# A change to a kernel

A Trainium2 kernel in raw Bass. Each change is traced through the code before it is run; then its result is given, and at the end why.

## The inputs

From the reference program:

~~~python
kernel_name = 'mk_xattn_ffn_d2_seqx_r8_52d185'
~~~

The reference program's inputs, by name, type and shape:

~~~text
x: float32 [4, 256, 256]
ctx_512: float32 [4, 256, 64]
mask_SxS2_bk1: bool [256, 256]
mask_BxS2_bf0: bool [4, 256]
L0_xattn_Wq: float32 [2048, 256]
L0_xattn_w_kc_q: float32 [16, 128, 192]
L0_xattn_w_kc_kv: float32 [16, 128, 64]
L0_xattn_W_qr: float32 [16, 192, 64]
L0_xattn_W_kr: float32 [16, 64, 64]
L0_xattn_Wo: float32 [256, 2048]
L0_ffn_w_fc: float32 [1024, 256]
L0_ffn_w_proj: float32 [256, 1024]
L1_xattn_Wq: float32 [64, 64]
L1_xattn_bq: float32 [64]
L1_xattn_Wk: float32 [64, 64]
L1_xattn_bk: float32 [64]
L1_ffn_w_router: float32 [256]
L1_ffn_b_router: float32 []
L1_ffn_norm1_w: float32 [256]
L1_ffn_wv: float32 [256, 256]
L1_ffn_bv: float32 [256]
L1_ffn_wo: float32 [256, 256]
L1_ffn_norm2_w: float32 [256]
L1_ffn_w_gate: float32 [256, 704]
L1_ffn_w_up: float32 [256, 704]
L1_ffn_w_down: float32 [704, 256]
~~~

## The kernel

This version passes the check below. Parts that the changes do not touch are left out, as marked.

~~~python
from contextlib import ExitStack
import concourse.bass as bass
from concourse import mybir
ALU = mybir.AluOpType
ACT = mybir.ActivationFunctionType
AX = mybir.AxisListType.X
F32 = mybir.dt.float32
F32R = mybir.dt.float32r
BF16 = mybir.dt.bfloat16
U16 = mybir.dt.uint16
U8 = mybir.dt.uint8
ABSMAX = bass.bass_isa.ReduceOp.absmax
P = 128
B, S, D = 4, 256, 256
TOK = B * S
NT = TOK // P
DK = D // P
H, K, DC, DCQ, R = 16, 128, 64, 192, 64
PAIRS = H // 2
RT = 2 * DCQ // P
CH = 512
FF0 = 4 * D
FT0 = FF0 // P
# ... lines 24 to 26 left out
FP8_MAX = 448.0
# ... lines 28 to 43 left out
A_ID = 0
# ... lines 45 to 55 left out
def build(nc, x, ctx_t, ctx_n, blob, const_a, const_b, wq1_t, wk1_t, attn_mask, key_mask,
          w_fc_t, w_proj_t, small, w_router, wv_t, wo, w_gate, w_up, w_down, out):
    with ExitStack() as ctx:
        def sb(name, shape, dt=F32):
            return ctx.enter_context(nc.sbuf_tensor(name, shape, dt))
        def sem(name):
            return ctx.enter_context(nc.semaphore(name))
        xs = sb("xs", [P, NT, D])
        xn = sb("xn", [P, NT, D])
# ... lines 65 to 81 left out
        wfc8 = sb("wfc8", [P, DK, FF0], BF16)
        wpr8 = sb("wpr8", [P, FT0, D], BF16)
        bf_m = sb("bf_m", [P, 2, TOK], BF16)
        ident16 = sb("ident16", [P, P], BF16)
        stats = sb("stats", [P, NT, 6])
        mv = sb("mv", [P, NT, 2])
# ... lines 88 to 90 left out
        rstd = sb("rstd", [P, NT])
        r1 = sb("r1", [P, NT])
        r2 = sb("r2", [P, NT])
        ssq = sb("ssq", [P, NT])
        score = sb("score", [P, NT])
        c_m = sb("c_m", [P, NT])
# ... lines 97 to 109 stand in the diff
            def part(name, shape, dt=F32R):
                return loop_only.enter_context(nc.sbuf_tensor(name, shape, dt))
            xnT = [part(f"xnT{i}", [P, DK, TOK]) for i in range(2)]
            w1 = [[part(f"w1_{j}_{i}", [P, DK, 2 * DCQ]) for i in range(2)] for j in range(2)]
            wqk = [[part(f"wqk_{j}_{i}", [P, 2, RT * P]) for i in range(2)] for j in range(2)]
            qcs = [[part(f"qcs_{j}_{i}", [P, 2, CH]) for i in range(2)] for j in range(RING)]
            uT = [[part(f"uT_{j}_{i}", [P, CH]) for i in range(2)] for j in range(2)]
            kvT = [part(f"kvT{i}", [P, TOK]) for i in range(2)]
            rot = part("rot", [P, 2, CH], F32)
            wtmp = part("wtmp", [P, RT * P], F32)
        wd = sb("wd", [P, FT1, D])
        wvs = sb("wvs", [P, DK, D])
        wos = sb("wos", [P, DK, D])
# ... lines 123 to 130 left out
        tailT = sb("tailT", [P, DK, TOK])
        tail_all = sb("tail_all", [P, 2 * 2 * RT * CH])
        tails = [tail_all[:, i * 2 * RT * CH:(i + 1) * 2 * RT * CH].rearrange("p (a r s) -> p a r s", a=2, r=RT)
                 for i in range(2)]
        big = cT
        relu = big[:, :, :]
        wst = xn[:].rearrange("p t d -> p (t d)")
        wst2 = ctxT[:].rearrange("p a t -> p (a t)")
        t16 = tail_all[:].bitcast(BF16)
# ... lines 140 to 145 stand in the diff
        wu = blobs[:, DK * FF1:2 * DK * FF1].rearrange("p (a b) -> p a b", a=DK)
        wvo = cb[:, 0:DK * D].rearrange("p (a b) -> p a b", a=DK)
        bvo = cb[:, DK * D:(DK + 1) * D]
        bvb = cb[:, (DK + 1) * D:(DK + 1) * D + DK * P].rearrange("p (a b) -> p a b", a=DK)
        bank = [ctx.enter_context(nc.psum_tensor(f"bank{i}", [P, 512], F32)) for i in range(8)]
        pq, pu, pT, pV, pC, pW = bank[0], bank[2], bank[4], bank[5], bank[6], bank[7]
        pS = [bank[1], bank[3]]
        def fold_bank(f, i):
            return bank[i] if f == 0 and i < 4 else pW
        d_x, d_ca, d_cb, d_ctx, d_small, d_mask = (sem(n) for n in
                                                    ("d_x", "d_ca", "d_cb", "d_ctx", "d_small", "d_mask"))
# ... lines 157 to 162 left out
        const_ready, ident16_ready = sem("const_ready"), sem("ident16_ready")
        norm_ready = sem("norm_ready")
# ... lines 165 to 173 left out
        q_ready, rope_ready = sem("q_ready"), sem("rope_ready")
        u_ready, u_copied = sem("u_ready"), sem("u_copied")
        scores_ready, max_ready, probs_ready = sem("scores_ready"), sem("max_ready"), sem("probs_ready")
        probsT_ready, probsT_copied = sem("probsT_ready"), sem("probsT_copied")
        pv_ready, cn_ready = sem("pv_ready"), sem("cn_ready")
# ... lines 179 to 192 stand in the diff
        vo_ready, vo_copied = sem("vo_ready"), sem("vo_copied")
        bvb_ready, wgu_ready = sem("bvb_ready"), sem("wgu_ready")
        res_ready, h_ready, ssq_ready = sem("res_ready"), sem("h_ready"), sem("ssq_ready")
        h2_ready = sem("h2_ready")
        gate_ready, silu_ready, act_ready = sem("gate_ready"), sem("silu_ready"), sem("act_ready")
        down_ready, y_ready, base_ready = sem("down_ready"), sem("y_ready"), sem("base_ready")
        base_added = sem("base_added")
        ident = ca[:, A_ID:A_ID + P]
# ... lines 201 to 209 left out
        def res_bank(t):
            return bank[t]
        def silu(n):
            return tails[0][:, n % 2, 0, :]
        def gatedT(ft, lo, n):
            m = min(P, FF1 - ft * P)
            return [tails[0][:, 0, 1:3, :], tails[0][:, 1, 1:3, :], tails[1][:, 0, 0:2, :], tails[1][:, 1, 0:2, :],
                    big[:, 4:5, :].rearrange("p a (b s) -> p (a b) s", b=2),
                    big[:, 5:6, :].rearrange("p a (b s) -> p (a b) s", b=2)][ft][0:m, lo // CH, lo % CH:lo % CH + n]
        block = ctx.enter_context(nc.Block())
        @block.sync
        def _(sp):
            x_v = x.rearrange("(t p) d -> p t d", p=P)
            sp.dma_start(xs[:, 0:4, :], x_v[:, 0:4, :]).then_inc(d_x, 16)
            sp.dma_start(xs[:, 4:8, :], x_v[:, 4:8, :]).then_inc(d_x2, 16)
# ... lines 225 to 230 left out
            sp.dma_start(sm[:], small).then_inc(d_small, 16)
            sp.wait_ge(turned, 4)
            sp.dma_start(wst.rearrange("p (k f) -> p k f", k=DK),
                         w_fc_t.rearrange("(k p) f -> p k f", p=P)).then_inc(d_fc, 16)
            sp.wait_ge(kv_ready, 2)
            sp.dma_start(wst2.rearrange("p (k f) -> p k f", k=FT0),
# ... lines 237 to 263 left out
        def _(pool):
            steps = [0]
            def in_order(ins):
                steps[0] += 1
                ins.then_inc(pool_step, 1)
                pool.wait_ge(pool_step, steps[0])
            def power(n, a, b, o):
# ... lines 271 to 277 stand in the diff
            pool.wait_ge(d_ca, 16)
            pool.wait_ge(d_ctx, 32)
            for i, tab in enumerate((A_CT, A_ST)):
                t = ca[:, tab:tab + S].unsqueeze(1).to_broadcast([P, B, S])
                cv = ctxT[:, i, :].rearrange("p (b s) -> p b s", b=B)
                ins = pool.tensor_tensor(cv, cv, t, ALU.mult)
            in_order(ins)
            pool.tensor_tensor(ktmp[:], ctxT[:, 0, :], ctxT[:, 1, :], ALU.add).then_inc(kv_ready, 1)
            pool.wait_ge(kv_high, 1)
            in_order(pool.tensor_tensor(kvT[1][:], ktmp[:], kvT[0][:].bitcast(F32), ALU.subtract))
# ... lines 288 to 298 left out
            for b in range(B):
                ins = pool.tensor_tensor(ka[:, b], ka[:, b], kt[:, b], ALU.add)
            ins.then_inc(kv_ready, 1)
            pool.wait_ge(wmax_ready, 2)
            pool.partition_all_reduce(wmaxg[:], wmax[:], P, ABSMAX).then_inc(wmaxg_ready, 1)
            pool.wait_ge(wmaxg_ready, 2)
            for i, (src, dst) in enumerate(((wst, wfc8), (wst2, wpr8))):
                d8 = dst[:].rearrange("p a b -> p (a b)")
                for c in range(2):
                    v = src[:, c * FF0:(c + 1) * FF0]
                    a, m = ktmp[:, :], bf_m[:, 0, :]
                    s = bf_m[:, 1, :]
                    in_order(pool.tensor_scalar(v, v, wsi[:, i:i + 1], None, ALU.mult))
                    in_order(pool.tensor_scalar(s, v, 0.0, 2.0, ALU.is_ge, ALU.mult))
                    in_order(pool.tensor_scalar(s, s, -1.0, None, ALU.add))
                    in_order(pool.tensor_tensor(a, v, s, ALU.mult))
                    in_order(pool.tensor_scalar(m, a, 2.0 ** 20, 2.0 ** 14, ALU.mult, ALU.max))
                    in_order(pool.tensor_tensor(a, a, m, ALU.add))
                    in_order(pool.tensor_tensor(a, a, m, ALU.subtract))
# ... lines 318 to 320 left out
                ins.then_inc(w8_ready, 1)
                pool.wait_ge(w8_ready, i + 1)
# ... lines 323 to 325 left out
            for b in range(B):
# ... lines 327 to 329 left out
                ins = pool.tensor_tensor(mb, mb, kb, ALU.add)
            ins.then_inc(mbias_ready, 1)
            pool.wait_ge(d_small, 16)
            pool.wait_ge(rot_ready, ALLQ)
            for k in range(DK):
                in_order(pool.memset(bvb[:, k, :], 1.0))
                ins = pool.tensor_scalar(bvb[:, k, :], bvb[:, k, :], sm[:, M_BV + k:M_BV + k + 1], None, ALU.mult)
            ins.then_inc(bvb_ready, 1)
            def scale_rows(w):
                for k in range(DK):
                    ins = pool.tensor_scalar(w[:, k, :], w[:, k, :], sm[:, M_N2 + k:M_N2 + k + 1], None, ALU.mult)
                ins.then_inc(wgu_ready, 1)
# ... lines 342 to 363 stand in the diff
        @block.scalar
        def _(act):
            def turned_copy(first, dst, done, parts):
                for n, i in enumerate(parts):
                    act.wait_ge(turned, first + n + 1)
                    act.copy(dst[:, i % 2, (i // 2) * CH:(i // 2 + 1) * CH], bank[4 + i][:]).then_inc(done, 1)
            def fold_copy(f, i):
                pW = fold_bank(f, i)
                if i < 2:
                    act.wait_ge(prep_ready, 5 * f + i + 1)
                    act.copy(w1[f % 2][0][:, i, :], pW[:, 0:2 * DCQ]).then_inc(w1_high, 1)
                elif i < 4:
                    act.wait_ge(wqk_masked, 2 * f + i - 1)
                    act.copy(wqk[f % 2][0][:, i - 2, :], wtmp[:]).then_inc(wqk_high, 1)
                else:
                    act.wait_ge(prep_ready, 5 * f + i + 1)
                    act.copy(wkvo[:, f, :], pW[:, 0:D]).then_inc(wkvo_ready, 1)
# ... lines 381 to 387 left out
            for it in range(PAIRS + 1):
                f, g = it, it - 1
                for slot in range(SLOTS):
                    m = QSTEPS * it + slot // 2
                    if it == 0 and slot == 6:
                        act.wait_ge(kv_ready, 1)
                        act.copy(kvT[0][:], ktmp[:]).then_inc(kv_high, 1)
                    if g >= 0 and 3 <= slot <= NUNIT + 2:
# ... lines 396 to 399 left out
                        act.copy(probT[n % 2][:].rearrange("p a s -> p (a s)"), pT[:]).then_inc(probsT_copied, 1)
# ... lines 401 to 409 left out
                    if slot % 2 == 1 and m < ALLQ:
# ... lines 411 to 413 left out
                        act.copy(qcs[m % RING][0][:], rot[:]).then_inc(rope_high, 1)
                    v = m - 2
                    if slot % 2 == 1 and 0 <= v < ALLQ and v % RT == RT - 1:
                        n = v // RT
                        act.wait_ge(u_ready, v + 1)
                        if n >= 2:
                            act.wait_ge(scores_ready, NUNIT // 2 * (n - 1))
# ... lines 421 to 426 stand in the diff
                    n = 2 * i + c
# ... lines 428 to 456 stand in the diff
                               scale=sm[:, M_N1 + k:M_N1 + k + 1]).then_inc(vo_copied, 1)
            act.wait_ge(vo_ready, 3)
            act.copy(bvo, bank[2][:, 0:D]).then_inc(vo_copied, 1)
            def softmax(c):
                act.wait_ge(gated_ready, c + 1)
                for t in range(4 * c, 4 * c + 4):
                    act.activation(xn[:, t, :], xn[:, t, :], ACT.Exp, bias=c_m[:, t:t + 1],
# ... lines 464 to 466 left out
            def h_squares(c):
                for t in range(4 * c, 4 * c + 4):
                    act.wait_ge(h_ready, t + 1)
                    act.activation(mbias[:, t, :], hbuf(t), ACT.Square, accum_out=ssq[:, t:t + 1]).then_inc(ssq_ready, 1)
# ... lines 471 to 473 left out
            for n in range(2 * FT1):
# ... lines 475 to 478 left out
                act.activation(silu(n)[0:m, :], bank[2 * (n % 2)][0:m, :], ACT.Silu).then_inc(silu_ready, 1)
# ... lines 480 to 486 left out
        def _(dve):
            steps = [0]
            def in_order(ins):
                steps[0] += 1
                ins.then_inc(dve_step, 1)
                dve.wait_ge(dve_step, steps[0])
            def newton(n, o, lo=0, hi=NT):
                y, w, ve = c_y[:, lo:hi], c_t[:, lo:hi], c_ve[:, lo:hi]
                dve.wait_ge(power_ready, n)
                in_order(dve.tensor_tensor(w, y, y, ALU.mult))
                in_order(dve.tensor_tensor(w, w, ve, ALU.mult))
                in_order(dve.tensor_scalar(w, w, -0.5, 1.5, ALU.mult, ALU.add))
                in_order(dve.tensor_tensor(o[:, lo:hi], y, w, ALU.mult))
            def aggregate(n, lo=0, hi=NT):
                for t in range(lo, hi):
                    ins = dve.bn_aggr(mv[:, t, :], stats[:, t, :])
                in_order(ins)
                dve.tensor_scalar(c_ve[:, lo:hi], mv[:, lo:hi, 1], 1e-5, None, ALU.add).then_inc(variance_ready, 1)
                dve.wait_ge(variance_ready, n)
            def statistics(n):
                aggregate(n)
                newton(n, rstd)
            def normalise(t):
                return dve.tensor_scalar(xn[:, t, :], xs[:, t, :], mv[:, t, 0:1], rstd[:, t:t + 1],
                                         ALU.subtract, ALU.mult)
            def w1_low(f, i):
                dve.wait_ge(w1_high, 2 * f + i + 1)
                dve.tensor_tensor(w1[f % 2][1][:, i, :], fold_bank(f, i)[:, 0:2 * DCQ], w1[f % 2][0][:, i, :].bitcast(F32),
                                  ALU.subtract).then_inc(w1_parts, 1)
# ... lines 516 to 520 left out
            def wqk_low(f, i):
                dve.wait_ge(wqk_high, 2 * f + i + 1)
                dve.tensor_tensor(wqk[f % 2][1][:, i, :], wtmp[:], wqk[f % 2][0][:, i, :].bitcast(F32),
                                  ALU.subtract).then_inc(wqk_parts, 1)
            for t in range(NT):
                if t % 4 == 0:
                    dve.wait_ge((d_x, d_x2)[t // 4], 16)
                ins = dve.bn_stats(stats[:, t, :], xs[:, t, :])
            in_order(ins)
            statistics(1)
            for t in range(NT):
                normalise(t).then_inc(norm_ready, 1)
            dve.wait_ge(d_ca, 16)
            dve.tensor_copy(ident16[:], ident).then_inc(ident16_ready, 1)
            for i in range(2):
                w1_low(0, i)
            for i in range(4):
# ... lines 538 to 542 left out
                dst = (i % 2, slice((i // 2) * CH, (i // 2 + 1) * CH))
                dve.wait_ge(turned_high, i + 1)
                dve.tensor_tensor(xnT[1][:, dst[0], dst[1]], bank[4 + i][:], xnT[0][:, dst[0], dst[1]].bitcast(F32),
                                  ALU.subtract).then_inc(turned_copied, 1)
            for it in range(PAIRS + 1):
                f, g = it, it - 1
                for slot in range(SLOTS):
                    m = QSTEPS * it + slot // 2
                    v = m - 3
                    if g >= 0 and 1 <= slot <= NUNIT:
# ... lines 553 to 556 left out
                        dve.tensor_reduce(negmax[:, n % 2, :], pS[n % 2][:].rearrange("p (a s) -> p a s", a=2), AX, ALU.max,
                                          negate=True).then_inc(max_ready, 1)
                    if slot % 2 == 0 and 0 <= v < ALLQ and v % RT == RT - 1:
                        n = v // RT
                        dve.wait_ge(u_high, n + 1)
                        dve.tensor_tensor(uT[n % 2][1][:], pu[:], uT[n % 2][0][:].bitcast(F32),
                                          ALU.subtract).then_inc(u_copied, 1)
# ... lines 564 to 574 left out
                    if slot % 2 == 1 and m < ALLQ:
                        dve.wait_ge(rope_high, m + 1)
                        dve.tensor_tensor(qcs[m % RING][1][:], rot[:], qcs[m % RING][0][:].bitcast(F32),
                                          ALU.subtract).then_inc(rope_ready, 1)
                    if g >= 0 and slot >= 4 and slot % 2 == 0 and (slot - 4) // 2 < B:
# ... lines 580 to 583 left out
                        in_order(dve.reciprocal(rsum[:], pv[:, :, DC]))
# ... lines 585 to 598 left out
                    if g == 0 and slot == 10:
                        dve.wait_ge(d_fc, 16)
                        dve.tensor_reduce(wmax[:, 0:1], wst, AX, ALU.max, apply_absolute_value=True)\
                            .then_inc(wmax_ready, 1)
                    if g == 0 and slot == 11:
                        dve.wait_ge(d_pr, 16)
                        dve.tensor_reduce(wmax[:, 1:2], wst2, AX, ALU.max, apply_absolute_value=True)\
                            .then_inc(wmax_ready, 1)
                    if g == 1 and slot == 10:
                        dve.wait_ge(wmaxg_ready, 1)
                        in_order(dve.tensor_scalar(ws[:], wmaxg[:], 1.0 / FP8_MAX, 1e-6, ALU.mult, ALU.max))
                        dve.reciprocal(wsi[:], ws[:]).then_inc(wmaxg_ready, 1)
            for t in range(NT):
# ... lines 612 to 667 stand in the diff
            half = NT // 2
            groups = ((0, half), (half, NT))
            def gate_scores(gr):
                for t in range(*groups[gr]):
                    dve.scalar_tensor_tensor(out=xn[:, t, :], in0=xs[:, t, :], scalar=mv[:, t, 0:1], in1=qk1[:, t, :],
                                             op0=ALU.subtract, op1=ALU.mult).then_inc(norm_ready, 1)
            def mask_scores(gr):
                lo, hi = groups[gr]
                newton(3 + gr, rstd, lo, hi)
                dve.wait_ge(norm_ready, 2 * NT + hi)
                for t in range(lo, hi):
                    ins = dve.scalar_tensor_tensor(out=xn[:, t, :], in0=xn[:, t, :], scalar=rstd[:, t:t + 1],
                                                   in1=mbias[:, t, :], op0=ALU.mult, op1=ALU.add)
                in_order(ins)
            def largest(gr):
                lo, hi = groups[gr]
                dve.tensor_reduce(c_m[:, lo:hi], xn[:, lo:hi, :], AX, ALU.max, negate=True).then_inc(gated_ready, 1)
            def x3_tiles(gr):
                lo, hi = groups[gr]
                dve.wait_ge(soft_ready, hi)
                in_order(dve.reciprocal(c_r[:, lo:hi], ssq[:, lo:hi]))
                for t in range(lo, hi):
                    dve.scalar_tensor_tensor(out=xs[:, t, :], in0=xn[:, t, :], scalar=c_r[:, t:t + 1],
                                             in1=xs[:, t, :], op0=ALU.mult, op1=ALU.add).then_inc(x3_ready, 1)
                for t in range(lo, hi):
                    dve.wait_ge(x3_ready, t + 1)
                    ins = dve.bn_stats(stats[:, t, :], xs[:, t, :])
                in_order(ins)
                aggregate(5 + 3 * gr, lo, hi)
            def norm_tiles(gr):
                lo, hi = groups[gr]
                newton(5 + 3 * gr, rstd, lo, hi)
                for t in range(lo, hi):
                    normalise(t).then_inc(norm_ready, 1)
                in_order(dve.tensor_tensor(c_ve[:, lo:hi], rstd[:, lo:hi], rstd[:, lo:hi], ALU.mult))
                in_order(dve.tensor_tensor(c_ve[:, lo:hi], c_ve[:, lo:hi], mv[:, lo:hi, 1], ALU.mult))
                dve.tensor_scalar(c_ve[:, lo:hi], c_ve[:, lo:hi], 1e-6, None, ALU.add).then_inc(variance_ready, 1)
            def h_tiles(gr):
                newton(6 + 3 * gr, r1, *groups[gr])
                dve.wait_ge(vo_copied, 3)
                dve.wait_ge(norm_ready, 3 * NT + groups[gr][1])
                for t in range(*groups[gr]):
                    dve.wait_ge(res_ready, t + 1)
                    in_order(dve.scalar_tensor_tensor(out=atbuf(t), in0=res_bank(t)[:, 0:D], scalar=r1[:, t:t + 1],
                                                      in1=bvo, op0=ALU.mult, op1=ALU.add))
                    dve.tensor_tensor(hbuf(t), atbuf(t), xn[:, t, :], ALU.add).then_inc(h_ready, 1)
            def h_square(gr):
                lo, hi = groups[gr]
                dve.wait_ge(ssq_ready, hi)
                dve.tensor_scalar(c_ve[:, lo:hi], ssq[:, lo:hi], 1.0 / D, 1e-6, ALU.mult,
                                  ALU.add).then_inc(variance_ready, 1)
            def h2_tiles(gr):
                lo, hi = groups[gr]
                dve.wait_ge(variance_ready, 7 + 3 * gr)
                newton(7 + 3 * gr, r2, lo, hi)
                for t in range(lo, hi):
                    dve.tensor_scalar(hbuf(t), hbuf(t), r2[:, t:t + 1], None, ALU.mult).then_inc(h2_ready, 1)
# ... lines 725 to 736 stand in the diff
                    gate_scores(0)
                    mask_scores(0)
                    largest(0)
                if t >= 2:
                    ins = x2_tile(t - 2)
                if t == half + 1:
                    in_order(ins)
                    aggregate(3, 0, half)
            in_order(ins)
            aggregate(4, half, NT)
# ... lines 747 to 756 left out
            for n in range(2 * FT1):
                c, ft = n // FT1, n % FT1
                m = min(P, FF1 - ft * P)
                dve.wait_ge(silu_ready, n + 1)
                dve.tensor_tensor(gatedT(ft, c * CH, CH), bank[2 * (n % 2) + 1][0:m, :], silu(n)[0:m, :],
# ... lines 762 to 767 left out
                if n == 4:
                    dve.wait_ge(d_router, 16)
                    for t in range(NT):
                        ins = dve.scalar_tensor_tensor(out=wst2[:, t * D:(t + 1) * D], in0=xn[:, t, :], scalar=1.0,
# ... lines 772 to 774 left out
                    in_order(dve.tensor_scalar(routed[:], score[:], sm[:, M_BR:M_BR + 1], 0.0, ALU.add, ALU.is_gt))
                t = n - 4
                if 0 <= t:
                    dve.wait_ge(base_ready, 1)
                    dve.tensor_tensor(atbuf(t), atbuf(t), qk1[:, t, :], ALU.add).then_inc(base_added, 1)
            for t in range(NT):
                dve.wait_ge(down_ready, t + 1)
                dve.wait_ge(base_added, t + 1)
                in_order(dve.tensor_tensor(atbuf(t), bank[4 + t % 4][:, 0:D], atbuf(t), ALU.add))
# ... lines 784 to 786 left out
        def _(pe):
            def turn(n, src, ready, per, last_bank=False, parts=(0, 1, 2, 3)):
                for i in parts:
                    c, k = i // 2, i % 2
                    if i == 3 and last_bank:
                        pe.wait_ge(wkvo_ready, 1)
                    for t in range(4):
                        if k == 0:
                            pe.wait_ge(ready, per + 4 * c + t + 1)
                        ins = pe.transpose(bank[4 + i][:, t * P:(t + 1) * P], src(4 * c + t)[:, k * P:(k + 1) * P], ident)
                    ins.then_inc(turned, 1)
# ... lines 798 to 828 left out
            def latent_q(m):
# ... lines 830 to 836 left out
                for k in range(DK):
                    ins = product(pq[:], [w[:, k, r * P:(r + 1) * P] for w in w1[f % 2]],
                                  [w[:, k, c * CH:(c + 1) * CH] for w in xnT], k == 0, k == DK - 1)
# ... lines 840 to 851 left out
            def scores(g, k):
# ... lines 853 to 857 left out
                lo, hi = h * DC, (h + 1) * DC
                for st in range(2):
                    at = (b % 2) * S + st * P
                    ins = product(pS[n % 2][:, st * S:(st + 1) * S], [w[lo:hi, at:at + P] for w in uT[b // 2]],
                                  [w[lo:hi, b * S:(b + 1) * S] for w in kvT], True, True)
                ins.then_inc(scores_ready, 1)
            def turn_probs(g, k):
# ... lines 865 to 868 left out
                for lt in range(2):
                    for st in range(2):
                        ins = pe.transpose(pT[:, lt * S + st * P:lt * S + (st + 1) * P],
                                           prob[n % 2][:, st, lt * P:(lt + 1) * P], ident)
# ... lines 873 to 885 left out
            def turn_context(g, b):
# ... lines 887 to 890 left out
                for st in range(2):
                    ins = pe.transpose(pC[:, st * P:(st + 1) * P], cn[n % 2][:, st, :], ident)
                ins.then_inc(cT_ready, 1)
            def project(t, f):
                return pe.matmul(bank[OUT_BANK[t]][:, 0:D], cT[:, f, t * P:(t + 1) * P], wkvo[:, f, :],
# ... lines 896 to 899 left out
            turn(0, lambda t: xn[:, t, :], norm_ready, 0, True)
# ... lines 901 to 931 left out
            for t in range(NT):
                pe.wait_ge(cT_copied, B * (PAIRS - 1) + t // 2 + 1)
                if t == EARLY:
                    pe.wait_ge(probs_ready, NUNIT * PAIRS)
                    pe.wait_ge(probsT_copied, NUNIT * PAIRS)
                    pe.wait_ge(cn_ready, B * PAIRS)
                for f in range(PAIRS):
                    if t >= EARLY or f == PAIRS - 1:
# ... lines 940 to 951 stand in the diff
                    t = 2 * b + a
                    ins = pe.matmul(bank[4 + b][:, a * S:(a + 1) * S], proj1[:, 0, t * P:(t + 1) * P],
# ... lines 954 to 979 stand in the diff
                for k in range(DK):
                    ins = pe.matmul(bank[m][:, 0:D], wvs[:, k, m * P:(m + 1) * P], wos[:, k, :],
                                    start=(k == 0), stop=(k == DK - 1))
                ins.then_inc(vo_ready, 1)
            pe.wait_ge(bvb_ready, 1)
            for k in range(DK):
                ins = pe.matmul(bank[2][:, 0:D], bvb[:, k, :], wos[:, k, :], start=(k == 0), stop=(k == DK - 1))
            ins.then_inc(vo_ready, 1)
            for t in range(NT):
                pe.wait_ge(h8_ready, t + 1)
                if t >= 4:
                    pe.wait_ge(x2_ready, t - 3)
                for ft in range(FT0):
                    ins = pe.matmul(bank[4 + t % 4][:, 0:D], h8[:, ft, t * P:(t + 1) * P], wpr8[:, ft, :],
                                    start=(ft == 0), stop=(ft == FT0 - 1))
                ins.then_inc(mlp_ready, 1)
            def turn_norm(c):
                turn(1, lambda t: xn[:, t, :], norm_ready, 3 * NT, False, (2 * c, 2 * c + 1))
            def attend(c):
                pe.wait_ge(turned_copied, 6 + 4 * c)
                for t in range(4 * c, 4 * c + 4):
                    for k in range(DK):
                        ins = pe.matmul(res_bank(t)[:, 0:D], tailT[:, k, t * P:(t + 1) * P], wvo[:, k, :],
                                        start=(k == 0), stop=(k == DK - 1))
                    ins.then_inc(res_ready, 1)
# ... lines 1005 to 1009 left out
            turn(2, hbuf, h2_ready, 0, False, (0, 1))
            pe.wait_ge(h_ready, 4)
            for n in range(2 * FT1):
                c, ft = n // FT1, n % FT1
                if ft == 0:
                    pe.wait_ge(turned_copied, 8 + 4 * c)
                m = min(P, FF1 - ft * P)
                if n >= 2:
                    pe.wait_ge(act_ready, n - 1)
                for w, bk in ((wg, bank[2 * (n % 2)]), (wu, bank[2 * (n % 2) + 1])):
                    for k in range(DK):
                        ins = pe.matmul(bk[0:m, :], w[:, k, ft * P:ft * P + m], tailT[:, k, c * CH:(c + 1) * CH],
                                        start=(k == 0), stop=(k == DK - 1))
# ... lines 1023 to 1027 left out
                if n == 4:
                    turn(2, hbuf, h2_ready, 0, False, (2, 3))
            for t in range(NT):
# ... lines 1031 to 1036 left out
                for ft in range(FT1):
                    m = min(P, FF1 - ft * P)
                    ins = pe.matmul(bank[4 + t % 4][:, 0:D], gatedT(ft, t * P, P), wd[0:m, ft, :],
                                    start=(ft == 0), stop=(ft == FT1 - 1))
# ... lines 1041 to 1061 left out
def kernel(x, ctx_512, mask_SxS2_bk1, mask_BxS2_bf0, L0_xattn_Wq, L0_xattn_w_kc_q, L0_xattn_w_kc_kv,
# ... lines 1063 to 1084 left out
    small[:, M_N1:M_N1 + 2] = a(L1_ffn_norm1_w).reshape(DK, P).T
    small[:, M_N2:M_N2 + 2] = a(L1_ffn_norm2_w).reshape(DK, P).T
    small[:, M_BV:M_BV + 2] = a(L1_ffn_bv).reshape(DK, P).T
# ... lines 1088 to 1106 left out
~~~

## The check

Each version is built for the chip and then run in the instruction-level simulator with its race detector on. The run must end, and the outputs must be finite and agree with the reference within bounds. A version can fail by a data race, a semaphore race, a deadlock, NaN or inf, wrong values, a read of memory that it has not written, or a refusal by the build. The simulator fills memory that was never written with NaN and refuses most reads of bytes that still belong to an earlier tile.

## Change 1, to the kernel above

~~~diff
--- before.py
+++ after.py
@@ -97,13 +97,16 @@
         c_r = sb("c_r", [P, NT])
         routed = sb("routed", [P, NT], mybir.dt.uint32)
         minus_half = sb("minus_half", [P, NT])
-        plus_half = sb("plus_half", [P, 1])
         wmax = sb("wmax", [P, 2])
         wmaxg = sb("wmaxg", [P, 2])
         ws = sb("ws", [P, 2])
         wsi = sb("wsi", [P, 2])
-        amax = sb("amax", [P, 1])
-        amaxg = sb("amaxg", [P, 1])
+        spread = sb("spread", [P, 3, NT])
+        negmean = sb("negmean", [P, NT])
+        xscale = sb("xscale", [P, NT])
+        pad = sb("pad", [P, P])
+        ones = sb("ones", [P, P])
+        cast = sb("cast", [P, 4])
         zmax = sb("zmax", [P, 2 * FT0])
         sc = sb("sc", [P, 16])
         with ExitStack() as loop_only:
@@ -140,6 +143,7 @@
         h8 = t16[:, 0:FT0 * TOK].rearrange("p (f t) -> p f t", f=FT0)
         x8 = t16[:, FT0 * TOK:FT0 * TOK + NT * D].rearrange("p (t d) -> p t d", t=NT)
         x8T = t16[:, FT0 * TOK + NT * D:FT0 * TOK + NT * D + DK * TOK].rearrange("p (k t) -> p k t", k=DK)
+        steps_x = bf_m[:].rearrange("p a (t d) -> p (a t) d", d=D)
         hv = [wst2[:, 0:TOK], wst2[:, TOK:2 * TOK], ktmp[:, :]]
         hm = [bf_m[:, 0, :], bf_m[:, 1, :], prob[0][:].rearrange("p a s -> p (a s)").bitcast(BF16)]
         wg = blobs[:, 0:DK * FF1].rearrange("p (a b) -> p a b", a=DK)
@@ -179,14 +183,15 @@
         cT_ready, cT_copied = sem("cT_ready"), sem("cT_copied")
         attn_ready, x1_ready = sem("attn_ready"), sem("x1_ready")
         wmax_ready, wmaxg_ready, w8_ready = sem("wmax_ready"), sem("wmaxg_ready"), sem("w8_ready")
-        amax_ready, amaxg_ready = sem("amax_ready"), sem("amaxg_ready")
+        pad_ready, turned_max, cast_ready = sem("pad_ready"), sem("turned_max"), sem("cast_ready")
+        everywhere = sem("everywhere")
         inv_ready, v_ready, x8_ready = sem("inv_ready"), sem("v_ready"), sem("x8_ready")
+        m_ready = sem("m_ready")
         x8T_ready, x8T_copied = sem("x8T_ready"), sem("x8T_copied")
         z_ready, z_copied = sem("z_ready"), sem("z_copied")
-        zmax_ready, zmaxg_ready = sem("zmax_ready"), sem("zmaxg_ready")
-        root_wanted, root_ready, hscale_ready = sem("root_wanted"), sem("root_ready"), sem("hscale_ready")
+        hscale_ready = sem("hscale_ready")
         square_ready, h8_ready = sem("square_ready"), sem("h8_ready")
-        step_ready, sum_ready = sem("step_ready"), sem("sum_ready")
+        z2_ready, step_ready = sem("z2_ready"), sem("step_ready")
         mlp_ready, x2_ready = sem("mlp_ready"), sem("x2_ready")
         mbias_ready = sem("mbias_ready")
         gated_ready, soft_ready, x3_ready = sem("gated_ready"), sem("soft_ready"), sem("x3_ready")
@@ -271,7 +276,9 @@
                 pool.wait_ge(variance_ready, n)
                 pool.tensor_tensor(o, a, b, ALU.pow).then_inc(power_ready, 1)
             in_order(pool.memset(minus_half[:], -0.5))
-            in_order(pool.memset(plus_half[:], 0.5))
+            pool.memset(pad[:], 0.0)
+            pool.memset(ones[:], 1.0)
+            pool.memset(cast[:], 0.0)
             pool.memset(kva[:, :, DC:DC + 1], 1.0).then_inc(const_ready, 1)
             pool.wait_ge(const_ready, 1)
             power(1, c_ve[:], minus_half[:], c_y[:])
@@ -342,22 +349,15 @@
             pool.wait_ge(d_ffn1, 64)
             scale_rows(wg)
             power(2, c_ve[:], minus_half[:], c_y[:])
-            pool.wait_ge(amax_ready, 1)
-            pool.partition_all_reduce(amaxg[:], amax[:], P, ABSMAX).then_inc(amaxg_ready, 1)
+            pool.wait_ge(inv_ready, 1)
+            for t in range(NT):
+                pool.tensor_scalar(xn[:, t, :], xs[:, t, :], negmean[:, t:t + 1], xscale[:, t:t + 1],
+                                   ALU.add, ALU.mult).then_inc(v_ready, 1)
             scale_rows(wu)
-            pool.wait_ge(zmax_ready, 1)
-            pool.partition_all_reduce(sc[:, 1:2], sc[:, 0:1], P, ABSMAX).then_inc(zmaxg_ready, 1)
-            pool.wait_ge(root_wanted, 1)
-            pool.tensor_tensor(sc[:, 8:9], sc[:, 6:7], plus_half[:], ALU.pow).then_inc(root_ready, 1)
             def powers(n, gr):
                 lo, hi = gr * NT // 2, (gr + 1) * NT // 2
                 power(n, c_ve[:, lo:hi], minus_half[:, lo:hi], c_y[:, lo:hi])
-            for t in range(NT):
-                pool.wait_ge(step_ready, t + 1)
-                pool.tensor_tensor(hv[t % 3], hv[t % 3], hm[t % 3], ALU.add).then_inc(sum_ready, 1)
-                if t == 6:
-                    powers(3, 0)
-            for n, gr in ((4, 1), (5, 0), (6, 0), (7, 0), (8, 1), (9, 1), (10, 1)):
+            for n, gr in ((3, 0), (4, 1), (5, 0), (6, 0), (7, 0), (8, 1), (9, 1), (10, 1)):
                 powers(n, gr)
             pool.wait_ge(norm_ready, 4 * NT)
             pool.tensor_tensor(qk1[:], xs[:], xn[:], ALU.add).then_inc(base_ready, 1)
@@ -421,6 +421,24 @@
                         act.copy(uT[n % 2][0][:], pu[:]).then_inc(u_high, 1)
                     if f + 1 < PAIRS and slot in (2, 4, 7, 9, 10):
                         fold_copy(f + 1, (2, 4, 7, 9, 10).index(slot))
+            def step_sizes(c):
+                for t in range(4 * c, 4 * c + 4):
+                    act.wait_ge(v_ready, t + 1)
+                    act.activation(steps_x[:, t, :], xn[:, t, :], ACT.Abs, scale=2.0 ** 20).then_inc(m_ready, 1)
+            def x8T_copies(c):
+                act.wait_ge(x8T_ready, c + 1)
+                for k in range(DK):
+                    act.copy(x8T[:, k, c * CH:(c + 1) * CH],
+                             bank[4 + 2 * c + k][:].bitcast(BF16)[:, 0:CH]).then_inc(x8T_copied, 1)
+            def z_squares(c):
+                for n in range(c * FT0, (c + 1) * FT0):
+                    act.wait_ge(z_copied, n + 1)
+                    r = relu[:, n % FT0, c * CH:(c + 1) * CH]
+                    act.activation(r, r, ACT.Square).then_inc(z2_ready, 1)
+            step_sizes(0)
+            x8T_copies(0)
+            step_sizes(1)
+            x8T_copies(1)
             act.wait_ge(d_small, 16)
             for i in range(2):
                 for c in range(2):
@@ -428,29 +446,24 @@
                     act.wait_ge(qk_ready, n + 1)
                     act.activation(proj1[:, i, c * CH:(c + 1) * CH], bank[4 + n][0:HK1, :], ACT.Identity,
                                    bias=sm[0:HK1, M_BQ + i:M_BQ + i + 1]).then_inc(qk_copied, 1)
+            z_squares(0)
+            z_squares(1)
             for b in range(B):
                 act.wait_ge(qk_ready, 4 + b + 1)
                 act.activation(qk1[:, 2 * b:2 * b + 2, :].rearrange("p a s -> p (a s)"), bank[4 + b][:], ACT.Copy,
                                scale=float(HK1) ** -0.5).then_inc(qk_copied, 1)
-            for gr in range(2):
-                act.wait_ge(inv_ready, 1)
-                act.activation(xn[:, 4 * gr:4 * gr + 4, :], xn[:, 4 * gr:4 * gr + 4, :], ACT.Copy,
-                               scale=sc[:, 3:4]).then_inc(v_ready, 1)
-            for i in range(4):
-                act.wait_ge(x8T_ready, i + 1)
-                act.copy(x8T[:, i % 2, (i // 2) * CH:(i // 2 + 1) * CH],
-                         bank[4 + i][:].bitcast(BF16)[:, 0:CH]).then_inc(x8T_copied, 1)
             act.wait_ge(hscale_ready, 1)
             act.wait_ge(w8_ready, 2)
             act.wait_ge(mbias_ready, 1)
+            act.wait_ge(z2_ready, 2 * FT0)
             for t in range(NT):
                 r = relu[:, :, t * P:(t + 1) * P]
                 if t >= 3:
                     act.wait_ge(h8_ready, t - 2)
                 m = hm[t % 3].rearrange("p (f s) -> p f s", f=FT0)
-                act.activation(m, r, ACT.Square, scale=sc[:, 12:13])
+                act.activation(m, r, ACT.Copy, scale=sc[:, 1:2])
                 v = hv[t % 3].rearrange("p (f s) -> p f s", f=FT0)
-                act.activation(v, r, ACT.Square, scale=sc[:, 11:12]).then_inc(square_ready, 1)
+                act.activation(v, r, ACT.Copy, scale=sc[:, 0:1]).then_inc(square_ready, 1)
             for k in range(DK):
                 act.wait_ge(vo_ready, k + 1)
                 act.activation(wvo[:, k, :], bank[k][:, 0:D], ACT.Copy,
@@ -612,56 +625,60 @@
                 dve.wait_ge(attn_ready, t + 1)
                 dve.tensor_tensor(xs[:, t, :], bank[OUT_BANK[t]][:, 0:D], xs[:, t, :], ALU.add).then_inc(x1_ready, 1)
                 dve.wait_ge(x1_ready, t + 1)
-                ins = dve.bn_stats(stats[:, t, :], xs[:, t, :])
+                dve.bn_stats(stats[:, t, :], xs[:, t, :])
+                dve.tensor_reduce(spread[:, 0, t:t + 1], xs[:, t, :], AX, ALU.max)
+                ins = dve.tensor_reduce(spread[:, 1, t:t + 1], xs[:, t, :], AX, ALU.min)
             in_order(ins)
-            statistics(2)
+            aggregate(2)
+            mean = mv[:, :, 0]
+            dve.tensor_scalar(negmean[:], mean, -1.0, None, ALU.mult)
+            dve.tensor_tensor(spread[:, 0, :], spread[:, 0, :], mean, ALU.subtract)
+            in_order(dve.tensor_tensor(spread[:, 1, :], mean, spread[:, 1, :], ALU.subtract))
+            in_order(dve.tensor_tensor(spread[:, 2, :], spread[:, 0, :], spread[:, 1, :], ALU.max))
+            newton(2, rstd)
+            in_order(dve.tensor_tensor(spread[:, 0, :], spread[:, 2, :], rstd[:], ALU.mult))
+            dve.tensor_reduce(pad[:, 0:1], spread[:, 0, :], AX, ALU.max).then_inc(pad_ready, 1)
+            row0 = ident[:, 0:1]
+            dve.wait_ge(turned_max, 1)
+            in_order(dve.tensor_reduce(sc[:, 4:5], bank[7][:, 0:P], AX, ALU.max))
+            dve.tensor_scalar(cast[:, 0:1], sc[:, 4:5], FP8_MAX * 1e-6, row0, ALU.max, ALU.mult).then_inc(cast_ready, 1)
+            dve.wait_ge(everywhere, 1)
+            in_order(dve.tensor_scalar(sc[:, 2:3], bank[6][:, 0:1], 1.0 / FP8_MAX, None, ALU.mult))
+            in_order(dve.reciprocal(sc[:, 3:4], sc[:, 2:3]))
             dve.wait_ge(w8_ready, 1)
+            dve.tensor_scalar(xscale[:], rstd[:], sc[:, 3:4], None, ALU.mult).then_inc(inv_ready, 1)
             for t in range(NT):
-                ins = normalise(t)
-                ins.then_inc(norm_ready, 1)
-            dve.wait_ge(norm_ready, 2 * NT)
-            dve.tensor_reduce(amax[:], xn[:].rearrange("p t d -> p (t d)"), AX, ALU.max,
-                              apply_absolute_value=True).then_inc(amax_ready, 1)
-            dve.wait_ge(d_small, 16)
-            dve.wait_ge(amaxg_ready, 1)
-            in_order(dve.tensor_scalar(sc[:, 2:3], amaxg[:], 1.0 / FP8_MAX, 1e-6, ALU.mult, ALU.max))
-            dve.reciprocal(sc[:, 3:4], sc[:, 2:3]).then_inc(inv_ready, 1)
-            for gr in range(2):
-                v = xn[:, 4 * gr:4 * gr + 4, :]
-                v16 = v.bitcast(U16).rearrange("p t (d a) -> p (t d) a", a=2)[:, :, 1]
-                m = bf_m[:, gr, :]
-                dve.wait_ge(v_ready, gr + 1)
-                in_order(dve.tensor_scalar(m.bitcast(U16), v16, 0x7F80, None, ALU.bitwise_and))
-                in_order(dve.tensor_scalar(m, m, 1.5 * 2.0 ** 20, 1.5 * 2.0 ** 14, ALU.mult, ALU.max))
-                vf = v.rearrange("p t d -> p (t d)")
-                in_order(dve.tensor_tensor(vf, vf, m, ALU.add))
-                dve.tensor_tensor(x8[:, 4 * gr:4 * gr + 4, :].rearrange("p t d -> p (t d)"), vf, m,
-                                  ALU.subtract).then_inc(x8_ready, 1)
+                dve.wait_ge(m_ready, t + 1)
+                in_order(dve.scalar_tensor_tensor(out=xn[:, t, :], in0=steps_x[:, t, :], scalar=2.0 ** 14,
+                                                  in1=xn[:, t, :], op0=ALU.max, op1=ALU.subtract))
+                dve.scalar_tensor_tensor(out=x8[:, t, :], in0=steps_x[:, t, :], scalar=2.0 ** 14, in1=xn[:, t, :],
+                                         op0=ALU.max, op1=ALU.subtract).then_inc(x8_ready, 1)
             for n in range(2 * FT0):
                 c, ft = n // FT0, n % FT0
                 dve.wait_ge(z_ready, n + 1)
                 dve.tensor_scalar(relu[:, ft, c * CH:(c + 1) * CH], bank[n % 4][:], 0.0, 0.0, ALU.max, ALU.max,
                                   accum_out=zmax[:, n:n + 1]).then_inc(z_copied, 1)
             dve.wait_ge(z_copied, 2 * FT0)
-            dve.tensor_reduce(sc[:, 0:1], zmax[:], AX, ALU.max).then_inc(zmax_ready, 1)
-            in_order(dve.tensor_tensor(sc[:, 4:5], sc[:, 2:3], ws[:, 0:1], ALU.mult))
-            in_order(dve.tensor_tensor(sc[:, 4:5], sc[:, 4:5], sc[:, 4:5], ALU.mult))
-            dve.wait_ge(zmaxg_ready, 1)
-            in_order(dve.tensor_tensor(sc[:, 5:6], sc[:, 1:2], sc[:, 1:2], ALU.mult))
-            in_order(dve.tensor_tensor(sc[:, 5:6], sc[:, 5:6], sc[:, 4:5], ALU.mult))
-            in_order(dve.tensor_scalar(sc[:, 5:6], sc[:, 5:6], 1.0 / FP8_MAX, 1e-6, ALU.mult, ALU.max))
-            in_order(dve.reciprocal(sc[:, 7:8], sc[:, 5:6]))
-            dve.tensor_tensor(sc[:, 6:7], sc[:, 7:8], sc[:, 4:5], ALU.mult).then_inc(root_wanted, 1)
-            dve.wait_ge(root_ready, 1)
-            in_order(dve.reciprocal(sc[:, 9:10], sc[:, 8:9]))
-            in_order(dve.tensor_tensor(sc[:, 9:10], sc[:, 9:10], sc[:, 6:7], ALU.mult))
-            in_order(dve.tensor_tensor(sc[:, 9:10], sc[:, 9:10], sc[:, 8:9], ALU.add))
-            in_order(dve.tensor_scalar(sc[:, 11:12], sc[:, 9:10], 0.5, None, ALU.mult))
-            in_order(dve.tensor_tensor(sc[:, 13:14], sc[:, 5:6], ws[:, 1:2], ALU.mult))
-            dve.tensor_scalar(sc[:, 12:13], sc[:, 11:12], 1024.0, None, ALU.mult).then_inc(hscale_ready, 1)
+            dve.wait_ge(everywhere, 1)
+            dve.tensor_reduce(pad[:, 0:1], zmax[:], AX, ALU.max).then_inc(pad_ready, 1)
+            in_order(dve.tensor_tensor(sc[:, 5:6], sc[:, 2:3], ws[:, 0:1], ALU.mult))
+            in_order(dve.tensor_tensor(sc[:, 5:6], sc[:, 5:6], sc[:, 5:6], ALU.mult))
+            dve.wait_ge(turned_max, 2)
+            in_order(dve.tensor_reduce(sc[:, 4:5], bank[7][:, 0:P], AX, ALU.max))
+            in_order(dve.tensor_tensor(sc[:, 6:7], sc[:, 4:5], sc[:, 4:5], ALU.mult))
+            in_order(dve.tensor_tensor(sc[:, 6:7], sc[:, 6:7], sc[:, 5:6], ALU.mult))
+            in_order(dve.tensor_scalar(sc[:, 6:7], sc[:, 6:7], 1.0 / FP8_MAX, 1e-6, ALU.mult, ALU.max))
+            in_order(dve.reciprocal(sc[:, 7:8], sc[:, 6:7]))
+            in_order(dve.tensor_tensor(sc[:, 8:9], sc[:, 7:8], sc[:, 5:6], ALU.mult))
+            dve.tensor_scalar(cast[:, 0:1], sc[:, 8:9], row0, None, ALU.mult)
+            dve.tensor_scalar(cast[:, 1:2], sc[:, 8:9], 2.0 ** 20, row0, ALU.mult, ALU.mult)
+            dve.tensor_scalar(cast[:, 2:3], sc[:, 6:7], ws[:, 1:2], row0, ALU.mult, ALU.mult).then_inc(cast_ready, 1)
+            dve.wait_ge(everywhere, 2)
+            dve.tensor_copy(sc[:, 0:3], bank[6][:, 0:3]).then_inc(hscale_ready, 1)
+            dve.wait_ge(hscale_ready, 1)
             def x2_tile(t):
                 dve.wait_ge(mlp_ready, t + 1)
-                dve.scalar_tensor_tensor(out=xs[:, t, :], in0=bank[4 + t % 4][:, 0:D], scalar=sc[:, 13:14],
+                dve.scalar_tensor_tensor(out=xs[:, t, :], in0=bank[4 + t % 4][:, 0:D], scalar=sc[:, 2:3],
                                          in1=xs[:, t, :], op0=ALU.mult, op1=ALU.add).then_inc(x2_ready, 1)
                 dve.wait_ge(x2_ready, t + 1)
                 return dve.bn_stats(stats[:, t, :], xs[:, t, :])
@@ -725,12 +742,13 @@
             for t in range(NT + 2):
                 if t < NT:
                     dve.wait_ge(square_ready, t + 1)
-                    dve.tensor_scalar(hm[t % 3], hm[t % 3], 2.0 ** 14, None, ALU.max).then_inc(step_ready, 1)
-                if 1 <= t <= NT:
-                    dve.wait_ge(sum_ready, t)
-                    dve.tensor_tensor(h8[:, :, (t - 1) * P:t * P], hv[(t - 1) % 3].rearrange("p (f s) -> p f s", f=FT0),
-                                      hm[(t - 1) % 3].rearrange("p (f s) -> p f s", f=FT0),
-                                      ALU.subtract).then_inc(h8_ready, 1)
+                    dve.scalar_tensor_tensor(out=hv[t % 3], in0=hm[t % 3], scalar=2.0 ** 14, in1=hv[t % 3],
+                                             op0=ALU.max, op1=ALU.subtract).then_inc(step_ready, 1)
+                    dve.wait_ge(step_ready, t + 1)
+                    dve.scalar_tensor_tensor(out=h8[:, :, t * P:(t + 1) * P],
+                                             in0=hm[t % 3].rearrange("p (f s) -> p f s", f=FT0), scalar=2.0 ** 14,
+                                             in1=hv[t % 3].rearrange("p (f s) -> p f s", f=FT0),
+                                             op0=ALU.max, op1=ALU.subtract).then_inc(h8_ready, 1)
                 if t == NT:
                     dve.wait_ge(mbias_ready, 1)
                     dve.wait_ge(qk_copied, 8)
@@ -940,12 +958,44 @@
                         ins = project(t, f)
                 ins.then_inc(attn_ready, 1)
             pe.wait_ge(x1_ready, NT)
+            def largest_everywhere(n, w):
+                pe.wait_ge(pad_ready, n)
+                pe.transpose(bank[7][:, 0:P], pad[:], ident).then_inc(turned_max, 1)
+                pe.wait_ge(cast_ready, n)
+                pe.matmul(bank[6][:, 0:w], ones[:], cast[:, 0:w], start=True, stop=True).then_inc(everywhere, 1)
+            def turn_x8(c):
+                for t in range(4 * c, 4 * c + 4):
+                    pe.wait_ge(x8_ready, t + 1)
+                    for k in range(DK):
+                        ins = pe.transpose(bank[4 + 2 * c + k][:].bitcast(BF16)[:, t % 4 * P:(t % 4 + 1) * P],
+                                           x8[:, t, k * P:(k + 1) * P], ident16[:])
+                ins.then_inc(x8T_ready, 1)
+            def expand(c):
+                pe.wait_ge(x8T_copied, 2 * c + 2)
+                for n in range(c * FT0, (c + 1) * FT0):
+                    ft = n % FT0
+                    if n >= 4:
+                        pe.wait_ge(z_copied, n - 3)
+                    for k in range(DK):
+                        ins = pe.matmul(bank[n % 4][:], wfc8[:, k, ft * P:(ft + 1) * P],
+                                        x8T[:, k, c * CH:(c + 1) * CH], start=(k == 0), stop=(k == DK - 1))
+                    ins.then_inc(z_ready, 1)
+            pe.wait_ge(const_ready, 1)
+            largest_everywhere(1, 2)
+            pe.wait_ge(ident16_ready, 1)
+            turn_x8(0)
+            pe.wait_ge(w8_ready, 2)
+            expand(0)
+            pe.wait_ge(inv_ready, 1)
+            turn_x8(1)
+            pe.wait_ge(x8T_copied, 4)
             pe.wait_ge(d_wqk1, 32)
             pe.wait_ge(ctx1_here, 16)
             for i in range(2):
                 for c in range(2):
                     pe.matmul(bank[4 + 2 * i + c][0:HK1, :], wqk1[:, i, :], ctx1[:, c * CH:(c + 1) * CH],
                               start=True, stop=True).then_inc(qk_ready, 1)
+            expand(1)
             pe.wait_ge(qk_copied, 4)
             for b in range(B):
                 for a in range(2):
@@ -954,26 +1004,7 @@
                                     proj1[:, 1, b * S:(b + 1) * S], start=True, stop=True)
                 ins.then_inc(qk_ready, 1)
             pe.wait_ge(qk_copied, 8)
-            pe.wait_ge(ident16_ready, 1)
-            for i in range(4):
-                c, k = i // 2, i % 2
-                pe.wait_ge(x8_ready, c + 1)
-                for t in range(4):
-                    ins = pe.transpose(bank[4 + i][:].bitcast(BF16)[:, t * P:(t + 1) * P],
-                                       x8[:, 4 * c + t, k * P:(k + 1) * P], ident16[:])
-                ins.then_inc(x8T_ready, 1)
-            pe.wait_ge(w8_ready, 2)
-            for n in range(2 * FT0):
-                c, ft = n // FT0, n % FT0
-                pe.wait_ge(x8T_copied, 2 * c + 2)
-                if n >= 4:
-                    pe.wait_ge(z_copied, n - 3)
-                else:
-                    pe.wait_ge(x1_ready, NT)
-                for k in range(DK):
-                    ins = pe.matmul(bank[n % 4][:], wfc8[:, k, ft * P:(ft + 1) * P], x8T[:, k, c * CH:(c + 1) * CH],
-                                    start=(k == 0), stop=(k == DK - 1))
-                ins.then_inc(z_ready, 1)
+            largest_everywhere(2, 4)
             pe.wait_ge(d_wvo, 32)
             pe.wait_ge(z_copied, 2 * FT0)
             for m in range(DK):
~~~

### Trace

1. Hunks in order.
 - SBUF: `plus_half`, `amax`, `amaxg` go; `spread`, `negmean`, `xscale`, `pad`, `ones`, `cast` come (about 1.2 KB per partition).
 - `steps_x` is a new view of `bf_m`.
 - Semaphores: seven removed (`amax_ready`, `amaxg_ready`, `zmax_ready`, `zmaxg_ready`, `root_wanted`, `root_ready`, `sum_ready`); six added (`pad_ready`, `turned_max`, `cast_ready`, `everywhere`, `m_ready`, `z2_ready`).
 - Pool start: three memsets before the `const_ready` memset.
 - Pool tail: all-reduces, root and `sum_ready` adds go; a scaled `xn` loop on `v_ready` comes; all powers 3..10 run in one loop.
 - ACT: `step_sizes`, `x8T_copies`, `z_squares`; the h8 stage uses Copy with `sc[:, 1:2]` and `sc[:, 0:1]`.
 - DVE: spread statistics, maximum through the PE, new x8 loop, new scale arithmetic; the second `normalise` loop is removed.
 - DVE h8 stage: two `scalar_tensor_tensor` per tile.
 - PE: `largest_everywhere`, `turn_x8`, `expand`, reordered around the qk matmuls; banks 4 to 7 and 0 to 3.

2. Space and semaphores. The total cannot be formed from the printed lines; growth is small, and the semaphore count falls by one.

3. Who initialises `pad`, `ones`, `cast`? Pool, before `pool.memset(kva[:, :, DC:DC + 1], 1.0).then_inc(const_ready, 1)`. The Trainium skill gives each Q7 core its share in queue order, and an instruction completes when all eight cores have finished, so this completion covers the earlier memsets. The PE has `pe.wait_ge(const_ready, 1)`. The DVE writes `pad[:, 0:1]` long after `newton(1)`, whose `power_ready` follows Pool's own `const_ready` wait. Initialised and ordered.

4. Global maximum, first round. DVE writes `pad[:, 0:1]` and raises `pad_ready` to 1. The PE transposes into `bank[7][:, 0:P]`; row 0 holds the 128 maxima, other rows zero. DVE waits `turned_max` 1, reduces into `sc[:, 4:5]`, and multiplies by `row0`, which keeps partition 0 alone. The PE sums with `ones` into `bank[6][:, 0:2]`, and DVE reads it after `everywhere` 1. Earlier users of banks 6 and 7 are behind `pe.wait_ge(x1_ready, NT)` for the projection. Operands are SBUF or one PSUM input on VectorE, which is legal.

5. DVE dependencies in the spread arithmetic. `negmean` and the two differences follow the waited `bn_aggr` in `aggregate(2)`. The second difference is under `in_order`, so `spread[:, 2, :]` reads finished data from the strict FIFO. `newton(2, rstd)` waits `power_ready` 2, which Pool gives before its new `pool.wait_ge(inv_ready, 1)`. There is no cycle here.

6. Is `xn` free when Pool overwrites it? `wst` views `xn`; Pool itself quantised it earlier and waited `w8_ready`. Pool then gives `v_ready` 1..8. ACT writes `steps_x[:, t, :]` in `bf_m` after `v_ready`, hence after Pool's use of `bf_m` in that loop. DVE waits `m_ready` t+1, computes max(m, 2^14) - v under `in_order`, then x8 = max - xn. With m = |v|·2^20 the fp32 spacing at m is 2^(e-3), which is the intended three-bit rounding.

7. Can the new order of PE, ACT and DVE lock? ACT `step_sizes(0)` gives `m_ready` 4; DVE makes x8 tiles 0..3; PE `turn_x8(0)` fills banks 4 and 5; ACT copies, then `step_sizes(1)` gives `m_ready` 8. DVE finishes x8 and takes z tiles, so `expand(0)` passes its waits `z_copied` 1..4 for n = 4..7. `turn_x8(1)` fills banks 6 and 7 after `inv_ready`, whose DVE producer is behind both bank reads. The qk matmuls into banks 4 to 7 wait `x8T_copied` 4. `expand(1)` waits `z_copied` 5..12, all supplied. `z_squares(1)` needs `z_copied` 16, which does not depend on later ACT work. This segment runs through.

8. Second round. `largest_everywhere(2, 4)` follows `qk_copied` 8, so banks 6 and 7 are drained. The second `cast` writes follow the first matmul through `everywhere` 1. `sc[:, 0:3]` is copied from bank 6 and waited through `hscale_ready`. The copied columns are h scale, h scale times 2^20, and the output scale used by `x2_tile` as `sc[:, 2:3]`; they match the ACT reads.

9. h8 stage, t = 0, 3, 7: ACT refills slot t % 3 after `h8_ready` t - 2, which is the last DVE read of that slot. DVE waits `step_ready` t+1 between its two instructions. Dropping Pool from the chain leaves no waiter on `sum_ready`. This closes.

10. Removed block: which waits went with `norm_ready`? The deleted lines are `ins = normalise(t)`, `ins.then_inc(norm_ready, 1)` and `dve.wait_ge(norm_ready, 2 * NT)`. The replacement loop increments `x8_ready`, and Pool's replacement of the normalisation increments `v_ready`. No added line increments `norm_ready`. With NT = 8:
 - before: first normalise 8, second 16, `gate_scores` 24, `norm_tiles` 32;
 - after: first normalise 8, `gate_scores` 16, `norm_tiles` 24.

11. Are the waiters adapted? `mask_scores` keeps `dve.wait_ge(norm_ready, 2 * NT + hi)`. For group 0, hi = 4, so it needs 20. At that point the first loop has given 8 and `gate_scores(0)` 4, total 12. The DVE is in order, so `gate_scores(1)` and `norm_tiles`, the only later printed producers, stand behind this wait on the same queue.

12. Could an unprinted producer supply the missing 8? The unprinted lines are common to both versions. The old thresholds (2 * NT after two loops, 2 * NT + hi, 3 * NT + groups, `turn(1, ..., norm_ready, 3 * NT, ...)`, Pool's `4 * NT`) each match exactly the four printed loops. Eight hidden early increments would let the old waits pass before the data they guard was complete, so the passing counts leave no room for them. Even unlimited other progress does not raise 12 to 20.

13. Consequence elsewhere. With DVE stopped, `largest(0)` never gives `gated_ready`, ACT's `softmax` waits, PE's `turn_norm` wait of 3 * NT + 1 = 25 is never reached, and Pool stops at a later power. All engines wait on the DVE's unreached counts.

14. Weighing. No race, uninitialised read or illegal operand was found ahead of the gate stage, and the values reach x2 in order. The missing eight `norm_ready` increments stop the DVE on every schedule in `mask_scores(0)`: 12 against 20. The forecast is a hang.

Verdict before the run: it deadlocks (chance of passing: 4 in 100).

### Result

The version deadlocked.

~~~text
DeadlockException: Deadlock detected!
simulate(): machine quiescent with 38 timeline(s) still parked — deadlock:
  core 0 I-1095: parked on SemWait { wait: SyncWait { sync_type: semaphore, id: 179, ant_name: Some("gated_ready"), wait_mode: sem_ge_imm, wait_value: Some(1), wait_reg: None }, receive_overhead_ns: 8 }
  core 0 I-2331: parked on SemWait { wait: SyncWait { sync_type: semaphore, id: 122, ant_name: Some("norm_ready"), wait_mode: sem_ge_imm, wait_value: Some(20), wait_reg: None }, receive_overhead_ns: 7 }
[cut]
~~~

## Trying a fix

Steps 10 to 12 found this fault: `I-2331`'s `norm_ready` wait for 20 is `mask_scores(0)`'s `2 * NT + hi`, reached at 12; `I-1095` is `softmax(0)` wanting `gated_ready` 1. The remaining output is cut. Eight increments are needed: supplying them per `xn` tile keeps every later threshold.

~~~diff
--- before.py
+++ after.py
@@ -650,6 +650,7 @@
             for t in range(NT):
                 dve.wait_ge(m_ready, t + 1)
-                in_order(dve.scalar_tensor_tensor(out=xn[:, t, :], in0=steps_x[:, t, :], scalar=2.0 ** 14,
-                                                  in1=xn[:, t, :], op0=ALU.max, op1=ALU.subtract))
+                dve.scalar_tensor_tensor(out=xn[:, t, :], in0=steps_x[:, t, :], scalar=2.0 ** 14, in1=xn[:, t, :],
+                                         op0=ALU.max, op1=ALU.subtract).then_inc(norm_ready, 1)
+                dve.wait_ge(norm_ready, NT + t + 1)
                 dve.scalar_tensor_tensor(out=x8[:, t, :], in0=steps_x[:, t, :], scalar=2.0 ** 14, in1=xn[:, t, :],
                                          op0=ALU.max, op1=ALU.subtract).then_inc(x8_ready, 1)
~~~

The first loop gives 8 and the x8 loop brings 16, so `gate_scores(0)` reaches 20 and the later thresholds 24, 25 to 32 fit again. Each wait for `NT + t + 1` still orders the write of `xn` before its second use, in place of `in_order`. No semaphore or space is added. The remaining risk is a second fault in the gate stage, or values out of bounds from the new rounding, neither of which the stopped run could show. Chance of passing: 87 in 100.

The patched version passed the check.

The run confirms that eight `norm_ready` increments were all that was missing; the patched version was not run on a chip. The patch cures the fault: each increment marks a real write of `xn`, and the wait for `NT + t + 1` does the work of the `in_order` wait it replaces, so no part of the change is given up. Lowering every later threshold by NT would be another place to mend. That `I-1095` is `softmax(0)` is likely only, since the call stands in a left-out line.

## Why change 1 failed

The rule comes from the code: a wait for at least a count passes only if the increments that can come before it reach that count. Before the change, the deleted normalisation loop supplied NT of the increments that the later waits counted on. The loops that replaced it signalled on other semaphores. The fault would harm a chip run too (not run): the Trainium skill's page on debugging hangs lists unsatisfiable semaphore waits as a usual cause.

The trace in hindsight. The forecast was right: steps 10 and 11 decided it. Step 9 is false in a detail: "t = 0, 3, 7: ACT refills slot t % 3 after `h8_ready` t - 2" does not hold for t = 0, where `if t >= 3` skips the wait and the slot gets its first fill. Step 12 argued about left-out lines; the parked wait settles that no hidden producer supplied the rest. The trace named no second fault, and the patched version showed none.

To carry over. When a change adds, removes or moves increments of a cumulatively counted semaphore, recount them and check every later wait on that semaphore, on all engines, against the increments that can come before it.
